# Transformer block: masked 16-head cross-attention, layer normalisation and feed-forward network

A Trainium2 kernel in raw Bass, and a series of changes to it. Each change is traced through the code, then its result is given.

In each part every engine runs a generator that walks windows of slots (48 in the attention part), and `due` tells it which item has which step in a slot, so several items are in flight at once. In the attention part the sync engine loads x and context chunks into `raw`. The scalar engine copies each chunk to a high part, the vector engine subtracts to get a low part, and the tensor engine combines the parts in three matmuls per step for keys, queries and values. Scores are formed once for row maxima in `max_ps` and once transposed in `st_ps` for the exponentials, and `side_by_side` interleaves the feed-forward part late in the run. Order between engines comes from semaphores such as `hi_done`, `lo_done`, `lin_step` and `max_read`, whose awaited counts are a fixed amount per item plus an index within the item, and `consts`, which counts the set-up writes once.

## The inputs

The reference program's inputs, by name, type and shape:

~~~text
x: float32 [16, 512, 512]
ctx_1024: float32 [16, 512, 512]
L0_xattn_Wq: float32 [512, 512]
L0_xattn_bq: float32 [512]
L0_xattn_Wk: float32 [512, 512]
L0_xattn_bk: float32 [512]
L0_xattn_Wv: float32 [512, 512]
L0_xattn_bv: float32 [512]
L0_xattn_Wo: float32 [512, 512]
L0_xattn_bo: float32 [512]
L0_xattn_ln1_g: float32 [512]
L0_xattn_ln1_b: float32 [512]
L0_xattn_W1: float32 [512, 2048]
L0_xattn_b1: float32 [2048]
L0_xattn_W2: float32 [2048, 512]
L0_xattn_b2: float32 [512]
L0_xattn_ln2_g: float32 [512]
L0_xattn_ln2_b: float32 [512]
~~~

## The kernel

This version passes the check below. Parts that the changes do not touch are left out, as marked.

~~~python
import numpy as np
import concourse.bass as bass
from concourse import mybir
from contextlib import ExitStack
F32 = mybir.dt.float32
F32R = mybir.dt.float32r
BF16 = mybir.dt.bfloat16
U32 = mybir.dt.uint32
F16 = mybir.dt.float16
ALU = mybir.AluOpType
ACT = mybir.ActivationFunctionType
AX_X = mybir.AxisListType.X
P = 128
HEADS = 16
MASKED = -1e30
LN_EPS = 1e-5
PROB_BITS = 10
NORM_BOUND = 24.0
HALF_TOP = 16384.0
SUM_TOP = 8192.0
BACK = 2
class Item:
    def __init__(self, n):
        self.n, self.parity = n, n % 2
def due(window, slot, slots, items, first, span=1):
    for back in range(BACK + 1):
        k = slot + slots * back - first
        if 0 <= k < span and 0 <= window - back < items:
            yield Item(window - back), k
def after_first(steps):
    return [(item, k) for item, k in steps if item.n]
def wait_for(eng, sem, per, item, c):
    if per * item.n + c > 0:
        eng.wait_ge(sem, per * item.n + c)
def side_by_side(first, second, start, pace):
    at = 0
    for _ in first:
        at += 1
        if at > start and (at - start) % pace == 0:
            next(second)
    for _ in second:
        pass
class Bounds:
    def __init__(self, nc, stack, w1, w2, b1, g1, be1):
        def sb(name, shape, dt=F32):
            return stack.enter_context(nc.sbuf_tensor(name, shape, dt))
        def sem(name):
            return stack.enter_context(nc.semaphore(name))
        self.w1, self.w2 = (w.rearrange("r (c n) -> (r c) n", n=512) for w in (w1, w2))
        self.pairs = w2.shape[0] // (2 * P)
        self.mixed_w2 = nc.dram_tensor("mixed_w2", [P, self.pairs, 7, 256], F32, kind="Internal").ap()
# ... lines 52 to 65 left out
        self.rows = nc.dram_tensor("scan_rows", [P, 4], F32, kind="Internal").ap()
# ... lines 67 to 76 left out
    def tiles(self, step):
        w, k = (self.w2, step) if step < self.pairs else (self.w1, step - self.pairs)
        return [w[(2 * k + n) * P:(2 * k + n + 1) * P, :] for n in (1, 0)]
    def column(self, step):
        return 1 if step < self.pairs else 0
def attention(nc, stack, xT, cT, weights, biases, ctx_rows, stored, load_first, load_vectors, bounds):
    B, D, S = xT.shape
    KT = D // P
    GROUPS = HEADS // 4
    HD = D // HEADS
    QT = S // P
    VW = 3 * HD + 2
    SLOTS = 12 * GROUPS
    SCALE = float(HD) ** -0.5
    PROB_BIAS = PROB_BITS * float(np.log(2.0))
    assert D == S == 512 and HD == 32 and B % 2 == 0 and B > BACK
    CTX_LOAD = 14
    CTX_SPLIT = 24
    X_LOAD = 28
    X_SPLIT = 37
    LIN = 32
    OUT = LIN + 4
    MAX_AT = LIN + 25
    ROW_AT = MAX_AT + 11
    ST_AT = ROW_AT + 6
    PV_AT = ST_AT + 3
    UNITS = [("v", 0), ("v", 1), ("k", 0), ("q", 0), ("v", 2), ("k", 1), ("q", 1), ("v", 3),
             ("k", 2), ("q", 2), ("k", 3), ("q", 3)]
    KQ_INDEX = {u: n for n, u in enumerate(u for u in UNITS if u[0] != "v")}
    GROUP_READY = {t: OUT + 4 * UNITS.index(("q", t)) + 1 for t in range(GROUPS)}
    FIRST_LOADS = LIN + 4 * UNITS.index(("v", QT - 1)) + 5 - SLOTS
    VECTOR_LOADS = GROUP_READY[GROUPS - 1] - SLOTS + 1
    SCAN_LOAD = 42
    SCAN_LOOK = SLOTS + 2
    MIX = SLOTS - 2
    MIX_STORE = SLOTS + 11
    SCANS = 2
    MAX_UNITS = [(0, (0, 1, 2, 3)), (1, (0, 1)), (1, (2, 3)), (2, (0,)), (2, (1,)), (2, (2,)), (2, (3,)),
                 (3, (0,)), (3, (1,)), (3, (2,)), (3, (3,))]
    NMAX = len(MAX_UNITS)
    ST_UNITS = [((0, 0),), ((1, 0), (3, 3 * P)), ((2, 0),)]
    ST_WIDTH = [4 * P, 4 * P, 2 * P]
    FIRST = ("v", "c", "k", "q")
    FIRST_SPLITS = {at: [(w, j) for j in range(KT)] for w, at in (("k", LIN + 1), ("q", LIN + 5))}
    FIRST_TURN = [("v", j // 2) if j % 2 == 0 else ("c", j // 2) for j in range(2 * KT)]
    SHARED_MOVES = 2
    NCHUNK = 2 * KT
    CONSTS = 5 + 3 + 3 + 2
    RAW = KT
    PROBS = 4
    def sem(name):
        return stack.enter_context(nc.semaphore(name))
    with ExitStack() as held:
        def sb(name, shape, dt):
            return held.enter_context(nc.sbuf_tensor(name, shape, dt))
        with ExitStack() as place:
            place.enter_context(nc.sbuf_tensor("first_at", [P, 4, KT, S], F32))
            first = place.enter_context(nc.sbuf_tensor("first", [P, len(FIRST), KT, S], F32))
# ... lines 135 to 139 left out
        W = {w: sb(f"w{w}", [P, 2, KT, D], F32R) for w in "vkq"}
        raw = sb("raw", [P, RAW, D], F32)
        V = sb("V", [P, 2, QT, HEADS, VW], BF16)
        vf = sb("vf", [P, D], F32)
        heads = sb("heads", [P, GROUPS, 2, 4, S], F32R)
        maxima = sb("maxima", [P, 2, QT, 4], F32)
        negmax_parts = sb("negmax_parts", [P, 2, 4, QT], F32)
        rows = sb("rows", [P, 2, 32], F32)
        osum = sb("osum", [P, QT, HD], F32)
        onorm = sb("onorm", [P, 2, QT, 4, HD], F32)
        bias = {"k": sb("bk", [P, GROUPS], F32), "q": sb("bq", [P, GROUPS], F32)}
        identb = sb("identb", [P, P], BF16)
        mask_q = sb("mask_q", [P, S], BF16)
        mask_q0 = sb("mask_q0", [P, P], BF16)
        mask_k = sb("mask_k", [P, 2, P], BF16)
        mask_k0 = sb("mask_k0", [P, 1, P], BF16)
        lin_ps = held.enter_context(nc.psum_tensor("lin_ps", [P, 2, 512], F32))
        max_ps = held.enter_context(nc.psum_tensor("max_ps", [P, 2, 512], F32))
        st_ps = held.enter_context(nc.psum_tensor("st_ps", [P, 2, 512], F32))
        o_ps = held.enter_context(nc.psum_tensor("o_ps", [P, 2, 512], F32))
    consts = sem("consts")
    const_loaded = sem("const_loaded")
    first_rows = sem("first_rows")
# ... lines 163 to 176 left out
    neg_step = sem("neg_step")
    rows_ready = sem("rows_ready")
    rows_loaded = [sem(f"rows_loaded{i}") for i in range(2)]
    st_done = sem("st_done")
    exp_done = sem("exp_done")
    pl_done = sem("pl_done")
    pv_done = sem("pv_done")
    o_step = sem("o_step")
    o_out = sem("o_out")
    def chunk_of(kind, j):
        return {"c": 3 * KT, "x": 4 * KT}[kind] + j
    firsts = {"v": W["v"], "c": acts["c"], "k": W["k"], "q": W["q"]}
    def first_tile(kind):
        return FIRST.index(kind)
    def first_split(chunks, split_chunk):
        for kind, j in chunks:
            g = first_tile(kind)
            n = FIRST_TURN.index((kind, j)) if kind in "vc" else g * KT + j
            split_chunk(n, first_loaded[g * KT + j], first[:, g, j, :], firsts[kind][:, :, j, :])
    def heads_moves(t):
        for part in range(3):
            for i in range(4):
                four = stage[32 * i:32 * i + 32, t % 2, :, :, :].rearrange("p a b n -> p (a b) n")
                pick = (four[:, 0:3:2, :], four[:, 1:3, :], four[:, 0:4:3, :])[part]
                yield heads[32 * part:32 * part + 32, t, :, i, :].bitcast(F32), pick.bitcast(F32)
    def sync(sp):
# ... lines 203 to 210 left out
        for j in range(KT):
            sp.dma_start(raw[:, j, :], xT[0, j * P:(j + 1) * P, :]).then_inc(raw_loaded[j], 16)
        sp.wait_ge(consts, 1)
        sp.dma_start(ctx_rows.rearrange("(b s) d -> b s d", s=S)[:, 0, :],
                     onorm[0:B, 0, :, :, :].rearrange("p q h d -> p (q h d)")).then_inc(first_rows, 16)
        for src, at in bounds.small_at:
            sp.dma_start(bounds.small[:, at], src).then_inc(bounds.small_loaded, 16)
        def source(a, item, j):
            return a[item.n, j * P:(j + 1) * P, :]
        for window in range(B + BACK):
            for s in range(SLOTS):
                for item, _ in due(window, s, SLOTS, B, SCAN_LOAD):
                    for n, src in enumerate(bounds.tiles(item.n)):
                        wait_for(sp, lo_done, NCHUNK, item, chunk_of("x", n) + 1)
                        sp.dma_start(raw[:, n, :], src).then_inc(raw_loaded[n], 16)
                for item, _ in due(window, s, SLOTS, B, MIX_STORE):
                    if item.n < bounds.pairs:
                        blocks = raw[:, :, :].rearrange("p i (h n) -> p (i h) n", n=256)
                        wait_for(sp, bounds.mixed, 5, item, 5)
                        for at, src in ((slice(0, 2), blocks[:, 0:4:3, :]), (slice(2, 4), blocks[:, 1:3, :]),
                                        (slice(4, 7), blocks[:, 4:7, :])):
                            sp.dma_start(bounds.mixed_w2[:, item.n, at, :], src).then_inc(bounds.mix_stored, 16)
                if (window, s) == (B, SCAN_LOOK - SLOTS + 2):
                    sp.wait_ge(bounds.kept, B)
                    sp.dma_start(bounds.rows, bounds.top[:, :]).then_inc(bounds.spread, 16)
                    sp.wait_ge(bounds.spread, 16)
                    sp.dma_start(raw[:, 0, :], bounds.rows.rearrange("p c -> (p c)").rearrange("(a n) -> a n", a=1)
                                 .to_broadcast([P, 4 * P])).then_inc(bounds.gathered, 16)
                for t in range(GROUPS):
                    for item, _ in due(window, s, SLOTS, B, GROUP_READY[t]):
                        wait_for(sp, lin_out, len(UNITS), item, UNITS.index(("q", t)) + 1)
                        wait_for(sp, st_done, SLOTS, item, 12 * t + 12 - SLOTS)
                        for n, (dst, src) in enumerate(heads_moves(t)):
                            if item.n == 0 and t < SHARED_MOVES and n % 2:
                                continue
                            sp.dma_start(dst, src).then_inc(heads_loaded[t], 16)
                if (window, s) == (B, FIRST_LOADS):
                    sp.wait_ge(lin_step, SLOTS * (B - 1) + 4 * UNITS.index(("v", QT - 1)) + 4)
# ... lines 249 to 253 left out
                    load_vectors(sp)
                for j in range(KT):
                    for item, _ in after_first(due(window, s, SLOTS, B, CTX_LOAD + j)):
                        src = source(cT, item, j)
                        wait_for(sp, lo_done, NCHUNK, item, chunk_of("x", j) + 1 - NCHUNK)
                        if j < SCANS:
                            wait_for(sp, bounds.seen, SCANS, item, 2)
                        if item.n <= bounds.pairs:
                            wait_for(sp, bounds.mix_stored, 48, item, 0)
                        sp.dma_start(raw[:, j, :], src).then_inc(raw_loaded[j], 16)
                    for item, _ in after_first(due(window, s, SLOTS, B, X_LOAD + 2 * j)):
                        src = source(xT, item, j)
                        wait_for(sp, lo_done, NCHUNK, item, chunk_of("c", j) + 1)
                        sp.dma_start(raw[:, j, :], src).then_inc(raw_loaded[j], 16)
                for t in range(GROUPS):
                    for item, _ in due(window, s, SLOTS, B, PV_AT + 12 * t + 14):
                        f = t * P
                        dst = ctx_rows[item.n * S:(item.n + 1) * S, f:f + P]
                        dst = dst.rearrange("(q p) n -> p q n", p=P)
                        src = onorm[:, t % 2, :, :, :].rearrange("p q h d -> p q (h d)")
                        wait_for(sp, o_out, HEADS, item, 4 * t + 4)
                        sp.dma_start(dst[1:P, 0, :], src[1:P, 0, :]).then_inc(stored[t % 2], 16)
                        sp.dma_start(dst[:, 1:QT, :], src[:, 1:QT, :]).then_inc(stored[t % 2], 16)
                for t in range(GROUPS):
                    for item, _ in due(window, s, SLOTS, B, ROW_AT + 12 * t):
# ... lines 279 to 285 left out
    def gpsimd(pool):
        zeros = osum[:, 0:2, :].rearrange("p q d -> p (q d)").bitcast(BF16)
        pool.memset(onorm[0:B, 0, :, :, :].rearrange("p q h d -> p (q h d)"), 0.0).then_inc(consts, 1)
        pool.memset(osum[:, 0:2, :], 0.0).then_inc(consts, 1)
        pool.wait_ge(consts, 2)
        pool.memset(heads[96:98, :, 1, :, :].bitcast(F32), 1.0).then_inc(consts, 1)
        pool.wait_ge(consts, 3)
        pool.memset(V[:, :, :, :, 3 * HD:VW], 1.0).then_inc(consts, 1)
        pool.wait_ge(consts, 4)
        pool.affine_select(out=identb[:, :], in_=zeros, compare_op=ALU.not_equal, fill=1.0,
                           base=0, pattern=[[-1, P]], channel_multiplier=1).then_inc(consts, 1)
        pool.memset(mask_q[:, 0:S - P], 0.0).then_inc(consts, 1)
        pool.affine_select(out=mask_q[:, S - P:S], in_=zeros, compare_op=ALU.is_gt, fill=MASKED,
                           base=0, pattern=[[-1, P]], channel_multiplier=1).then_inc(consts, 1)
        pool.affine_select(out=mask_q0[:, :], in_=zeros, compare_op=ALU.is_gt, fill=MASKED,
                           base=0, pattern=[[-1, P]], channel_multiplier=1).then_inc(consts, 1)
        for tile, n in ((mask_k, 2), (mask_k0, 1)):
            for i in range(n):
                pool.affine_select(out=tile[:, i, :], in_=zeros, compare_op=ALU.is_gt, fill=MASKED,
                                   base=0, pattern=[[1, P]], channel_multiplier=-1).then_inc(consts, 1)
        pool.wait_ge(consts, CONSTS - 2)
        pool.memset(mask_q0[0:1, 0:1], 0.0).then_inc(consts, 1)
        pool.memset(mask_k0[0:1, :, 0:1], 0.0).then_inc(consts, 1)
        for window in range(B + BACK):
            for s in range(SLOTS):
                for item, k in due(window, s, SLOTS, B, ST_AT, SLOTS):
                    w = ST_WIDTH[k % 3]
                    wait_for(pool, exp_done, SLOTS, item, k + 1)
                    wait_for(pool, pv_done, SLOTS, item, k + 1 - 4)
                    pool.tensor_tensor(prob_lo[:, k % 4, 0:w], probs[:, k % PROBS, 0:w],
                                       prob_hi[:, k % 4, 0:w], ALU.subtract).then_inc(pl_done, 1)
                for n, (out, in0, op, in1) in enumerate(((4, 0, ALU.add, 1), (5, 2, ALU.add, 3), (6, 1, ALU.add, 2),
                                                         (0, 0, ALU.subtract, 2), (3, 3, ALU.subtract, 1))):
                    for item, _ in due(window, s, SLOTS, B, MIX + 3 * n):
# ... lines 320 to 322 left out
                        if n == 0:
                            for i in range(SCANS):
                                wait_for(pool, raw_loaded[i], 48, item, 32)
                            wait_for(pool, lo_done, NCHUNK, item, chunk_of("x", KT - 1) + 1)
                        if n == 3:
                            wait_for(pool, bounds.seen, SCANS, item, SCANS + 2)
# ... lines 329 to 333 left out
    def scalar(act):
        def split(item, kind, j):
            wait_for(act, raw_loaded[j], 48 if j < SCANS else 32, item, 16 if kind == "x" else 0)
            act.activation(acts[kind][:, 0, j, :], raw[:, j, :], ACT.Copy).then_inc(hi_done, 1)
        def split_first(n, loaded, src, parts):
            act.wait_ge(loaded, 16)
            act.activation(parts[:, 0, :], src, ACT.Copy).then_inc(hi_done, 1)
        first_split(FIRST_TURN, split_first)
        for window in range(B + BACK):
            for s in range(SLOTS):
                if window == 0:
                    first_split(FIRST_SPLITS.get(s, []), split_first)
                for n, (kind, t) in enumerate(UNITS):
                    if kind == "v":
# ... lines 348 to 353 left out
                        for item, _ in due(window, s, SLOTS, B, OUT + 4 * n + 1):
                            wait_for(act, lin_out, len(UNITS), item, n + 1)
                            act.activation(V[:, item.parity, t, :, 2 * HD:3 * HD],
                                           vf[:, :].rearrange("p (h d) -> p h d", d=HD), ACT.Copy
                                           ).then_inc(v_mid, 1)
                    else:
                        for item, _ in due(window, s, SLOTS, B, OUT + 4 * n):
                            wait_for(act, lin_step, SLOTS, item, 4 * n + 4)
                            wait_for(act, heads_loaded[(t - 2) % GROUPS], 192, item, 192 if t > 1 else 0)
                            if item.n == 0 and (kind, t) == ("k", 0):
                                act.wait_ge(const_loaded, 32)
                            act.activation(stage[:, t % 2, "qk".index(kind), 0, :], lin_ps[:, n % 2, :],
                                           ACT.Identity, bias=bias[kind][:, t:t + 1]).then_inc(kq_hi, 1)
                for t in range(SHARED_MOVES):
                    if s + SLOTS * window == GROUP_READY[t]:
                        act.wait_ge(lin_out, UNITS.index(("q", t)) + 1)
                        for n, (dst, src) in enumerate(heads_moves(t)):
                            if n % 2:
                                act.dma_start(dst, src).then_inc(heads_loaded[t], 16)
                for j in range(KT):
                    for item, _ in after_first(due(window, s, SLOTS, B, CTX_SPLIT + 2 * j)):
                        wait_for(act, lin_step, SLOTS, item, 4 * UNITS.index(("k", 3)) + j + 1 - SLOTS)
                        split(item, "c", j)
                    for item, _ in due(window, s, SLOTS, B, X_SPLIT + 2 * j):
                        wait_for(act, lin_step, SLOTS, item, 4 * UNITS.index(("q", 3)) + j + 1 - SLOTS)
                        split(item, "x", j)
                for item, k in due(window, s, SLOTS, B, ST_AT, SLOTS):
                    w = ST_WIDTH[k % 3]
                    wait_for(act, st_done, SLOTS, item, k + 1)
                    wait_for(act, pl_done, SLOTS, item, k + 1 - PROBS)
                    wait_for(act, pv_done, SLOTS, item, k + 1 - 4)
                    act.activation(probs[:, k % PROBS, 0:w], st_ps[:, k % 2, 0:w], ACT.Exp, bias=PROB_BIAS,
                                   scale=SCALE)
# ... lines 387 to 390 left out
    def vector(dve):
        def split(item, kind, j):
            wait_for(dve, hi_done, NCHUNK, item, chunk_of(kind, j) + 1)
            dve.tensor_tensor(acts[kind][:, 1, j, :], raw[:, j, :], acts[kind][:, 0, j, :], ALU.subtract
                              ).then_inc(lo_done, 1)
        def split_first(n, loaded, src, parts):
            dve.wait_ge(hi_done, n + 1)
            dve.tensor_tensor(parts[:, 1, :], src, parts[:, 0, :], ALU.subtract).then_inc(lo_done, 1)
        first_split(FIRST_TURN, split_first)
        dve.memset(bounds.top[:, 0:SCANS], 0.0).then_inc(bounds.cleared, 1)
        def scales(dve):
            w1, w2, b1, norm = (bounds.top[:, n:n + 1] for n in range(4))
            value, power, scale, evac = bounds.value, bounds.power, bounds.scale, bounds.evac
            dve.wait_ge(bounds.kept, B + 1)
            dve.tensor_scalar(value[:, 0:2], bounds.top[:, 0:2], 1e-12, None, ALU.max).then_inc(bounds.step, 1)
            dve.tensor_scalar(value[:, 2:3], norm, NORM_BOUND, 1e-12, ALU.mult, ALU.max).then_inc(bounds.step, 1)
            dve.tensor_scalar(evac[:, 0:1], norm, 2.0 * D, None, ALU.mult).then_inc(bounds.step, 1)
            dve.wait_ge(bounds.step, 3)
            dve.scalar_tensor_tensor(out=value[:, 3:4], in0=w1, scalar=evac[:, 0:1], in1=b1,
                                     op0=ALU.mult, op1=ALU.add).then_inc(bounds.step, 1)
            dve.wait_ge(bounds.step, 4)
            dve.tensor_scalar(value[:, 3:4], value[:, 3:4], 1e-12, None, ALU.max).then_inc(bounds.step, 1)
            dve.wait_ge(bounds.step, 5)
            dve.tensor_scalar(power[:, :].bitcast(U32), value[:, :].bitcast(U32), 0x7F800000, None, ALU.bitwise_and
                              ).then_inc(bounds.step, 1)
            dve.wait_ge(bounds.step, 6)
            dve.reciprocal(scale[:, :], power[:, :]).then_inc(bounds.step, 1)
            dve.wait_ge(bounds.step, 7)
            dve.tensor_scalar(scale[:, 0:4:2], scale[:, 0:4:2], HALF_TOP, None, ALU.mult).then_inc(bounds.step, 1)
            dve.tensor_scalar(scale[:, 1:4:2], scale[:, 1:4:2], SUM_TOP, None, ALU.mult).then_inc(bounds.step, 1)
            dve.wait_ge(bounds.step, 9)
            dve.tensor_tensor(evac[:, 0:1], scale[:, 0:1], scale[:, 2:3], ALU.mult).then_inc(bounds.step, 1)
            dve.tensor_tensor(evac[:, 1:2], scale[:, 1:2], scale[:, 3:4], ALU.mult).then_inc(bounds.step, 1)
            dve.wait_ge(bounds.step, 11)
            dve.reciprocal(evac[:, 2:4], evac[:, 0:2]).then_inc(bounds.step, 1)
            dve.wait_ge(bounds.step, 12)
            dve.tensor_tensor(evac[:, 0:1], evac[:, 2:3], scale[:, 3:4], ALU.mult).then_inc(bounds.ready, 1)
            dve.tensor_scalar(bounds.less[:, :], evac[:, 3:4], -1.0, None, ALU.mult).then_inc(bounds.ready, 1)
        for window in range(B + BACK):
            for s in range(SLOTS):
                if window == 0:
                    first_split(FIRST_SPLITS.get(s, []), split_first)
                if (window, s) == (0, SLOTS - 1):
                    dve.wait_ge(bounds.small_loaded, 16 * len(bounds.small_at))
                    for column, at in ((2, bounds.b1_part), (3, bounds.norm_part)):
                        dve.tensor_reduce(bounds.top[:, column:column + 1], bounds.small[:, at], AX_X, ALU.max,
                                          apply_absolute_value=True).then_inc(bounds.seen, 1)
                for item, _ in due(window, s, SLOTS, B, SCAN_LOOK):
                    for n in range(SCANS):
                        wait_for(dve, raw_loaded[n], 48, item, 32)
                    wait_for(dve, bounds.kept, 1, item, 0)
                    dve.tensor_reduce(bounds.part[:, :], raw[:, 0:SCANS, :].rearrange("p i n -> p (i n)"), AX_X, ALU.max,
                                      apply_absolute_value=True).then_inc(bounds.seen, SCANS)
                    wait_for(dve, bounds.seen, SCANS, item, SCANS + 2)
                    if item.n == 0:
                        dve.wait_ge(bounds.cleared, 1)
                    top = bounds.top[:, bounds.column(item.n):bounds.column(item.n) + 1]
                    dve.tensor_tensor(top, top, bounds.part[:, :], ALU.max).then_inc(bounds.kept, 1)
                if (window, s) == (B, SCAN_LOOK - SLOTS + 10):
                    dve.wait_ge(bounds.gathered, 16)
# ... lines 451 to 453 left out
                for h in range(HEADS):
                    t, i = h // 4, h % 4
                    o = o_ps[:, h % 2, 0:QT * VW].rearrange("p (q w) -> p q w", w=VW)
                    for item, _ in due(window, s, SLOTS, B, PV_AT + 3 * h + 3):
                        wait_for(dve, pv_done, SLOTS, item, 3 * h + 3)
                        wait_for(dve, o_out, HEADS, item, h)
                        dve.tensor_reduce(osum[:, :, :],
                                          o[:, :, 0:3 * HD].rearrange("p q (c d) -> p q d c", c=3),
                                          AX_X, ALU.add).then_inc(o_step, 1)
                        dve.reciprocal(o[:, :, 3 * HD], o[:, :, 3 * HD]).then_inc(o_step, 1)
                    for item, _ in due(window, s, SLOTS, B, PV_AT + 3 * h + 4):
# ... lines 465 to 472 left out
                for t in range(GROUPS):
                    for item, _ in due(window, s, SLOTS, B, ROW_AT + 12 * t):
                        wait_for(dve, max_read, NMAX * GROUPS, item, NMAX * (t + 1))
                        wait_for(dve, rows_ready, GROUPS, item, t)
                        by_head = maxima[:, t % 2, :, :].rearrange("p q h -> p h q")
# ... lines 478 to 481 left out
                                                 op0=ALU.mult, op1=ALU.subtract).then_inc(neg_step, 1)
                        wait_for(dve, neg_step, 2 * GROUPS, item, 2 * t + 2)
                        wait_for(dve, rows_loaded[t % 2], 128, item, 64 * (t // 2))
                        dve.transpose(rows[:, t % 2, :].bitcast(U32),
                                      negmax_parts[:, :, :, :].rearrange("p c h q -> p (c h q)").bitcast(U32)
                                      ).then_inc(rows_ready, 1)
                for j in range(KT):
                    for item, _ in after_first(due(window, s, SLOTS, B, CTX_SPLIT + 2 * j + 2)):
                        split(item, "c", j)
                    for item, _ in due(window, s, SLOTS, B, X_SPLIT + 2 * j + 2):
                        split(item, "x", j)
                for n, (kind, t) in enumerate(UNITS):
                    if kind == "v":
                        vr = vf[:, :].rearrange("p (h d) -> p h d", d=HD)
                        for item, _ in due(window, s, SLOTS, B, OUT + 4 * n):
                            wait_for(dve, v_hi, QT, item, t + 1)
                            wait_for(dve, v_lo, QT, item, t)
                            dve.tensor_tensor(vr, lin_ps[:, n % 2, :].rearrange("p (h d) -> p h d", d=HD),
                                              V[:, item.parity, t, :, HD:2 * HD], ALU.subtract
# ... lines 501 to 506 left out
                    else:
                        qk = "qk".index(kind)
                        for item, _ in due(window, s, SLOTS, B, OUT + 4 * n):
                            wait_for(dve, kq_hi, len(KQ_INDEX), item, KQ_INDEX[kind, t] + 1)
                            if item.n == 0 and (kind, t) == ("k", 0):
                                dve.wait_ge(const_loaded, 32)
# ... lines 513 to 515 left out
                for t in range(GROUPS):
                    for item, k in due(window, s, SLOTS, B, MAX_AT + 12 * t, 12):
                        if k < NMAX:
                            q, hs = MAX_UNITS[k]
                            n = NMAX * t + k
                            if k == 0:
                                wait_for(dve, rows_ready, GROUPS, item, t - 1)
                            wait_for(dve, max_done, NMAX * GROUPS, item, n + 1)
                            w = P * (q + 1)
                            scores = max_ps[:, (MAX_AT + 12 * t + k) % 2, 0:len(hs) * w]
                            scores = scores.rearrange("p (h n) -> p h n", n=w)
                            mask = mask_q[:, S - w:S] if q else mask_q0[:, :]
                            dve.sem_inc(max_passed, 1)
                            for a, h in enumerate(hs):
                                last = dve.tensor_tensor_reduce(
                                    out=scores[:, a, :], in0=scores[:, a, :], in1=mask, scale=1.0,
                                    scalar=MASKED, op0=ALU.add, op1=ALU.max, accum_out=maxima[:, t % 2, q, h:h + 1])
                            last.then_inc(max_read, 1)
                yield
    def tensor(pe):
        def scores_for_max(item, t, k):
            q, hs = MAX_UNITS[k]
            bank = (MAX_AT + 12 * t + k) % 2
            n = NMAX * t + k
            if item.n == 0 and (t, k) == (0, 0):
                pe.wait_ge(consts, CONSTS)
            if k == 0:
                wait_for(pe, heads_loaded[t], 192, item, 192)
            wait_for(pe, max_read, NMAX * GROUPS, item, (n, n - 2)[k] if k < 2 else n - 1)
            w = P * (q + 1)
            for a, i in enumerate(hs):
                last = pe.matmul(max_ps[:, bank, a * w:(a + 1) * w], heads[0:96, t, 0, i, q * P:(q + 1) * P],
                                 heads[0:96, t, 1, i, 0:w], start=(a == 0), stop=(a == len(hs) - 1),
                                 skip_group_check=True)
            last.then_inc(max_done, 1)
        def linear(window, s):
            for n, (kind, t) in enumerate(UNITS):
                a = acts["x" if kind == "q" else "c"]
                for item, j in due(window, s, SLOTS, B, LIN + 4 * n, 4):
                    first = item.n == 0
                    if n == 0 and first:
                        pe.wait_ge(lo_done, FIRST_TURN.index(("c", j)) + 1)
                    elif n in (0, UNITS.index(("q", 0))):
                        wait_for(pe, lo_done, NCHUNK, item, chunk_of("cx"[n > 0], j) + 1)
                    elif first and (kind, t) == ("k", 0) and j == 0:
                        pe.wait_ge(lo_done, 3 * KT)
                    if j == 0:
                        wait_for(pe, lin_out, len(UNITS), item, n - 1)
                    for m, (aw, aa) in enumerate(((0, 0), (0, 1), (1, 0))):
                        if kind == "v":
                            last = pe.matmul(lin_ps[:, n % 2, :], a[:, aw, j, t * P:(t + 1) * P],
                                             W[kind][:, aa, j, :], start=(j == 0 and m == 0),
                                             stop=(j == KT - 1 and m == 2))
                        else:
                            last = pe.matmul(lin_ps[:, n % 2, :], W[kind][:, aw, j, t * P:(t + 1) * P],
                                             a[:, aa, j, :], start=(j == 0 and m == 0),
                                             stop=(j == KT - 1 and m == 2))
                    last.then_inc(lin_step, 1)
        def maximum_scores(window, s):
            for t in range(GROUPS):
                for item, k in due(window, s, SLOTS, B, MAX_AT + 12 * t, 12):
                    if k < NMAX:
                        scores_for_max(item, t, k)
# ... lines 579 to 611 left out
        def masks(window, s, opens):
            for item, k in due(window, s, SLOTS, B, ST_AT, SLOTS):
                unit = ST_UNITS[k % 3]
                tiles = st_ps[:, k % 2, :].rearrange("p (c n) -> p c n", n=P)[:, 0:KT:unit[-1][1] // P or KT, :]
                if opens:
                    wait_for(pe, exp_done, SLOTS, item, k + 1 - 2)
                last = pe.matmul(tiles, identb[:, :], mask_k[:, 0:len(unit), :] if k % 3 else mask_k0[:, :, :],
                                 start=opens, stop=not opens, skip_group_check=True)
                if not opens:
                    last.then_inc(st_done, 1)
# ... lines 622 to 650 left out
    def __init__(self, sync, gpsimd, scalar, vector, tensor):
        self.sync, self.gpsimd, self.scalar, self.vector, self.tensor = sync, gpsimd, scalar, vector, tensor
FRONT_VECTORS = ("bo", "g1", "be1")
BACK_VECTORS = ("b2", "g2", "be2")
class Early:
    def __init__(self, nc, stack, d):
        self.FIRST, self.RAW, self.U = 4, 6, 2
        with ExitStack() as place:
            def sb(name, shape, dt=F32):
                return place.enter_context(nc.sbuf_tensor(name, shape, dt))
# ... lines 661 to 666 left out
        self.stored = [stack.enter_context(nc.semaphore(f"stored{i}")) for i in range(2)]
        self.raw_loaded = [stack.enter_context(nc.semaphore(f"w_loaded{i}")) for i in range(self.RAW)]
        self.o_loaded = [stack.enter_context(nc.semaphore(f"o_loaded{u}")) for u in range(self.U)]
        self.x_loaded = stack.enter_context(nc.semaphore("x_loaded"))
        self.columns_loaded = stack.enter_context(nc.semaphore("columns_loaded"))
        self.front_loaded = stack.enter_context(nc.semaphore("front_loaded"))
        self.back_loaded = stack.enter_context(nc.semaphore("back_loaded"))
    def load_blocks(self, sp, u, rows, loaded):
        for b in range(P // 32):
            src = rows.rearrange("(a t) (j b f) -> b t j a f", t=32, f=32, b=P // 32)[b]
            dst = self.o_in[32 * b:32 * b + 32, u, :].rearrange("t (j a f) -> t j a f", f=32, a=P // 32)
            sp.dma_start(dst, src).then_inc(loaded[u], 16)
    def load_tokens(self, sp, ctx_rows, x):
        for u in range(self.U):
            self.load_blocks(sp, u, ctx_rows[u * P:(u + 1) * P, :], self.o_loaded)
        sp.dma_start(self.x_in[:, :, :], x.rearrange("(u p) n -> p u n", p=P)).then_inc(self.x_loaded, 16)
    def load_first(self, sp, ctx_rows, x, wo, columns):
        T = self.U * P
        for n in range(self.FIRST):
            sp.dma_start(self.raw[:, n, :], wo[n * P:(n + 1) * P, :]).then_inc(self.raw_loaded[n], 16)
        self.load_tokens(sp, ctx_rows[0:T, :], x[0:T, :])
        for tile, src in columns:
            sp.dma_start(tile[:, :], src).then_inc(self.columns_loaded, 16)
    def load_vectors(self, sp, vectors):
        for names, loaded in ((FRONT_VECTORS, self.front_loaded), (BACK_VECTORS, self.back_loaded)):
            for v in names:
                src = vectors[v].rearrange("(a n) -> a n", a=1)
                sp.dma_start(self.vec[v][:, :], src.to_broadcast([P, src.shape[1]])).then_inc(loaded, 16)
def feed(nc, stack, ctx_rows, x, wo, w1, w2, b1c, bvc, early, out, bounds, before):
    N, D = x.shape
    FF = w1.shape[1]
    KT, FT = D // P, FF // P
    U = early.U
    T = U * P
    CHUNKS = N // T
    SLOTS = FT
    assert early.FIRST == KT
    assert D == 512 and FT == 16 and N % T == 0 and CHUNKS % 2 == 0 and CHUNKS > BACK
    LOAD = 0
    ADD_BO = 2
    OTR = 2
    PROJ = 5
    RES = 6
# ... lines 710 to 716 left out
    STORE = RES2 + 9
    W1Q = FF // 512
    RAW = early.RAW
    PAIRS = FT // 2
    PRODUCTS = 7
    HALVES = ((0, 1, 2, 3), (4, 5, 6))
    HS = 4
    HF = 3
    def sem(name):
        return stack.enter_context(nc.semaphore(name))
# ... lines 727 to 729 left out
    x1_rows = nc.dram_tensor("x1_rows", [T, D], F32, kind="Internal").ap()
    with ExitStack() as held:
        def sb(name, shape, dt=F32):
            return held.enter_context(nc.sbuf_tensor(name, shape, dt))
        def skip(name, nbytes):
            sb(name, [P, nbytes], mybir.dt.uint8)
# ... lines 736 to 759 left out
        front = held.enter_context(nc.psum_tensor("front", [P, 2, 512], F32))
        h_ps = held.enter_context(nc.psum_tensor("h_ps", [P, 2, 512], F32))
        acc = held.enter_context(nc.psum_tensor("acc", [P, 4, 512], F32))
# ... lines 763 to 807 left out
    def w1_chunks(f):
        return KT + order.index(("w1", 4 * (f // (FT // W1Q)) + KT - 1)) + 1
    def w2_chunks(p):
        return KT + order.index(("w2", (PRODUCTS * (p + 1) - 1) // 2)) + 1
    def heads_group(n):
        last = 2 * n + 1
        end = 13824 + 7168 * (last // PRODUCTS) + 512 * (PRODUCTS + last % PRODUCTS + 1)
        return min((end - 1) // 16384, 4)
    def split_slot(n):
        return n if n < KT else PROJ + (n - KT) * 2 // 3
    def raw_slot(n):
        k = n % RAW
        return raw[:, k, :] if k < early.FIRST else more_raw[:, k - early.FIRST, :]
    def part_of(n, part):
        if n >= KT and order[n - KT][0] == "w2":
            return chunks[n][1][part]
        return chunks[n][1][:, part, :]
    def raw_of(n):
        if n >= KT and order[n - KT][0] == "w2":
            return raw_slot(n).rearrange("p (h n) -> p h n", h=2)
        return raw_slot(n)
    def weights_due(window, slot, behind=0):
        if window <= BACK:
            return [n for n in range(len(chunks)) if split_slot(n) + behind == slot + SLOTS * window]
        return []
    LNS = 2 * U + 4
# ... lines 834 to 837 left out
    BV_AT = PROJ - 1
    bv_parts = turned[:, 1, :, :, 0:P]
    def sync(sp):
        def token_rows(a, item):
            return a[item.n * T:(item.n + 1) * T, :]
# ... lines 843 to 906 left out
        def root(norm, item):
            wait_for(act, ln_var[norm], 1, item, 1)
            act.activation(sd[:, norm, :], ve[:, norm, :], ACT.Sqrt).then_inc(ln_sd[norm], 1)
# ... lines 910 to 974 left out
        def statistics(norm, item, u, tile):
            dve.bn_stats(stats[:, norm, u, :], tile).then_inc(ln_step[norm], 1)
        def variance(norm, item, tiles):
            wait_for(dve, ln_step[norm], LNS, item, U)
            dve.tensor_copy(gate[:, norm, :], stats[:, norm, 0, 0:1]).then_inc(ln_step[norm], 1)
            for u in range(U):
                dve.bn_aggr(mv[:, norm, u, :], stats[:, norm, u, :]).then_inc(ln_step[norm], 1)
            wait_for(dve, ln_step[norm], LNS, item, 2 * U + 1)
            dve.tensor_scalar(ve[:, norm, :], mv[:, norm, :, 1], LN_EPS, None, ALU.add).then_inc(ln_var[norm], 1)
            for u, tile in enumerate(tiles):
                dve.scalar_tensor_tensor(out=tile, in0=tile, scalar=mv[:, norm, u, 0:1],
                                         in1=vec[f"g{norm + 1}"][:, :], op0=ALU.subtract, op1=ALU.mult
                                         ).then_inc(ln_scaled[norm], 1)
# ... lines 988 to 1166 left out
INPUTS = ["xT", "cT", "x", "Wq", "Wk", "Wv", "Wo", "W1", "W2", "bq", "bk", "bv", "b1",
          "bo", "g1", "be1", "b2", "g2", "be2"]
FEED_AFTER = 38
FEED_PACE = 2
def build(nc, a, out):
    tokens, d = a["x"].shape
    ctx_rows = nc.dram_tensor("ctx_rows", [tokens, d], F32, kind="Internal").ap()
    vectors = {v: a[v] for v in FRONT_VECTORS + BACK_VECTORS}
    with ExitStack() as stack:
        bounds = Bounds(nc, stack, a["W1"], a["W2"], a["b1"], a["g1"], a["be1"])
        b1c = stack.enter_context(nc.sbuf_tensor("b1c", list(a["b1"].shape), F32))
        bvc = stack.enter_context(nc.sbuf_tensor("bvc", list(a["bv"].shape), F32))
# ... lines 1179 to 1186 left out
        def _(sp):
            side_by_side(one.sync(sp), two.sync(sp), one.full_slots + FEED_AFTER, FEED_PACE)
        @block.gpsimd
        def _(pool):
            side_by_side(one.gpsimd(pool), two.gpsimd(pool), one.full_slots + FEED_AFTER, FEED_PACE)
        @block.scalar
        def _(act):
            side_by_side(one.scalar(act), two.scalar(act), one.full_slots + FEED_AFTER, FEED_PACE)
        @block.vector
        def _(dve):
            side_by_side(one.vector(dve), two.vector(dve), one.full_slots + FEED_AFTER, FEED_PACE)
        @block.tensor
        def _(pe):
            side_by_side(one.tensor(pe), two.tensor(pe), one.full_slots + FEED_AFTER, FEED_PACE)
def kernel(**inputs):
    import concourse.bacc as bacc
    from concourse.bass_utils import run_bass_kernel_spmd
    def given(name):
        return np.asarray(inputs[name])
    def columns(v):
        return v.reshape(-1, P).T
# ... lines 1208 to 1217 left out
    for name in INPUTS:
        arrays["in_" + name] = np.ascontiguousarray(layout[name])
        args[name] = nc.dram_tensor("in_" + name, arrays["in_" + name].shape, F32, kind="ExternalInput").ap()
    out = nc.dram_tensor("out", [b * s, d], F32, kind="ExternalOutput").ap()
# ... lines 1222 to 1225 left out
~~~

## The check

Each version is built for the chip and then run in the instruction-level simulator with its race detector on. The run must end, and the outputs must be finite and agree with the reference within bounds. A version can fail by a data race (a PSUM bank conflict among them), a semaphore race, a deadlock, NaN or inf, wrong values, a read of memory that it has not written, or a refusal by the build. The simulator fills memory that was never written with NaN and refuses most reads of bytes that still belong to an earlier tile.

## Change 1, to the kernel above

~~~diff
--- before.py
+++ after.py
@@ -121,7 +121,7 @@
     FIRST_TURN = [("v", j // 2) if j % 2 == 0 else ("c", j // 2) for j in range(2 * KT)]
     SHARED_MOVES = 2
     NCHUNK = 2 * KT
-    CONSTS = 5 + 3 + 3 + 2
+    CONSTS = 5 + 6 + 3 + 2
     RAW = KT
     PROBS = 4
     def sem(name):
@@ -150,7 +150,7 @@
         bias = {"k": sb("bk", [P, GROUPS], F32), "q": sb("bq", [P, GROUPS], F32)}
         identb = sb("identb", [P, P], BF16)
         mask_q = sb("mask_q", [P, S], BF16)
-        mask_q0 = sb("mask_q0", [P, P], BF16)
+        mask_q0 = sb("mask_q0", [P, 4, P], BF16)
         mask_k = sb("mask_k", [P, 2, P], BF16)
         mask_k0 = sb("mask_k0", [P, 1, P], BF16)
         lin_ps = held.enter_context(nc.psum_tensor("lin_ps", [P, 2, 512], F32))
@@ -297,14 +297,15 @@
         pool.memset(mask_q[:, 0:S - P], 0.0).then_inc(consts, 1)
         pool.affine_select(out=mask_q[:, S - P:S], in_=zeros, compare_op=ALU.is_gt, fill=MASKED,
                            base=0, pattern=[[-1, P]], channel_multiplier=1).then_inc(consts, 1)
-        pool.affine_select(out=mask_q0[:, :], in_=zeros, compare_op=ALU.is_gt, fill=MASKED,
-                           base=0, pattern=[[-1, P]], channel_multiplier=1).then_inc(consts, 1)
+        for i in range(4):
+            pool.affine_select(out=mask_q0[:, i, :], in_=zeros, compare_op=ALU.is_gt, fill=MASKED,
+                               base=0, pattern=[[-1, P]], channel_multiplier=1).then_inc(consts, 1)
         for tile, n in ((mask_k, 2), (mask_k0, 1)):
             for i in range(n):
                 pool.affine_select(out=tile[:, i, :], in_=zeros, compare_op=ALU.is_gt, fill=MASKED,
                                    base=0, pattern=[[1, P]], channel_multiplier=-1).then_inc(consts, 1)
         pool.wait_ge(consts, CONSTS - 2)
-        pool.memset(mask_q0[0:1, 0:1], 0.0).then_inc(consts, 1)
+        pool.memset(mask_q0[0:1, :, 0:1], 0.0).then_inc(consts, 1)
         pool.memset(mask_k0[0:1, :, 0:1], 0.0).then_inc(consts, 1)
         for window in range(B + BACK):
             for s in range(SLOTS):
@@ -524,11 +525,14 @@
                             w = P * (q + 1)
                             scores = max_ps[:, (MAX_AT + 12 * t + k) % 2, 0:len(hs) * w]
                             scores = scores.rearrange("p (h n) -> p h n", n=w)
-                            mask = mask_q[:, S - w:S] if q else mask_q0[:, :]
+                            if q == 0:
+                                dve.tensor_reduce(maxima[:, t % 2, q, :], scores, AX_X, ALU.max
+                                                  ).then_inc(max_read, 1)
+                                continue
                             dve.sem_inc(max_passed, 1)
                             for a, h in enumerate(hs):
                                 last = dve.tensor_tensor_reduce(
-                                    out=scores[:, a, :], in0=scores[:, a, :], in1=mask, scale=1.0,
+                                    out=scores[:, a, :], in0=scores[:, a, :], in1=mask_q[:, S - w:S], scale=1.0,
                                     scalar=MASKED, op0=ALU.add, op1=ALU.max, accum_out=maxima[:, t % 2, q, h:h + 1])
                             last.then_inc(max_read, 1)
                 yield
@@ -543,9 +547,12 @@
                 wait_for(pe, heads_loaded[t], 192, item, 192)
             wait_for(pe, max_read, NMAX * GROUPS, item, (n, n - 2)[k] if k < 2 else n - 1)
             w = P * (q + 1)
+            if q == 0:
+                pe.matmul(max_ps[:, bank, :], identb[:, :], mask_q0[:, :, :], start=True, stop=False,
+                          skip_group_check=True)
             for a, i in enumerate(hs):
                 last = pe.matmul(max_ps[:, bank, a * w:(a + 1) * w], heads[0:96, t, 0, i, q * P:(q + 1) * P],
-                                 heads[0:96, t, 1, i, 0:w], start=(a == 0), stop=(a == len(hs) - 1),
+                                 heads[0:96, t, 1, i, 0:w], start=(q > 0 and a == 0), stop=(a == len(hs) - 1),
                                  skip_group_check=True)
             last.then_inc(max_done, 1)
         def linear(window, s):
~~~

The causal mask of the first query block is now laid into `max_ps` by a matmul of `identb` with a four-wide `mask_q0`, and the vector engine only reduces. Two things are to be checked: whether every score matmul of that unit adds onto the mask product in its `max_ps` bank, and whether `CONSTS` equals the increments of `consts` that the gpsimd stream now makes.

`MAX_UNITS[0]` is `(0, (0, 1, 2, 3))`, so `w` is 128 and the four score matmuls cover columns 0 to 511 of `max_ps[:, bank, :]`, which is one 2 KiB bank. The mask matmul stands after the `max_read` wait, which at `k` 0 asks for all `n` earlier units of the item. It writes those 512 columns on 128 partitions with `start=True`.

The PSUM page of the Trainium skill says that such a matmul clears the bank's written bits and sets those of its output, and that a later matmul without the flag adds where the bit is set. With `q` at 0, `start=(q > 0 and a == 0)` is false four times. Every score product therefore adds onto the mask.

On gpsimd, `consts` rises by 4 through the memset of `V`, by 1 for `identb`, 2 for `mask_q`, 4 for `mask_q0` and 3 for `mask_k` and `mask_k0`. That is 14, equal to `CONSTS - 2`. The two closing memsets make 16, which is `5 + 6 + 3 + 2`, and `scores_for_max` waits for all 16 before its first mask product. The new reduce still raises `max_read` once for the unit. It skips `dve.sem_inc(max_passed, 1)`, and no printed line waits for `max_passed`.

Verdict: it passes the check.

Result: the version passed the check.

## Change 2, to the kernel above

~~~diff
--- before.py
+++ after.py
@@ -93,7 +93,8 @@
     CTX_LOAD = 14
     CTX_SPLIT = 24
     X_LOAD = 28
-    X_SPLIT = 37
+    X_SPLIT = 33
+    FIRST_X_SPLIT = 37
     LIN = 32
     OUT = LIN + 4
     MAX_AT = LIN + 25
@@ -183,6 +184,10 @@
     pv_done = sem("pv_done")
     o_step = sem("o_step")
     o_out = sem("o_out")
+    def x_splits(window, slot, j, behind=0):
+        rest = after_first(due(window, slot, SLOTS, B, X_SPLIT + 2 * j + behind))
+        first = due(window, slot, SLOTS, 1, FIRST_X_SPLIT + 2 * j + behind)
+        return [item for item, _ in (*rest, *first)]
     def chunk_of(kind, j):
         return {"c": 3 * KT, "x": 4 * KT}[kind] + j
     firsts = {"v": W["v"], "c": acts["c"], "k": W["k"], "q": W["q"]}
@@ -374,7 +379,7 @@
                     for item, _ in after_first(due(window, s, SLOTS, B, CTX_SPLIT + 2 * j)):
                         wait_for(act, lin_step, SLOTS, item, 4 * UNITS.index(("k", 3)) + j + 1 - SLOTS)
                         split(item, "c", j)
-                    for item, _ in due(window, s, SLOTS, B, X_SPLIT + 2 * j):
+                    for item in x_splits(window, s, j):
                         wait_for(act, lin_step, SLOTS, item, 4 * UNITS.index(("q", 3)) + j + 1 - SLOTS)
                         split(item, "x", j)
                 for item, k in due(window, s, SLOTS, B, ST_AT, SLOTS):
@@ -488,7 +493,7 @@
                 for j in range(KT):
                     for item, _ in after_first(due(window, s, SLOTS, B, CTX_SPLIT + 2 * j + 2)):
                         split(item, "c", j)
-                    for item, _ in due(window, s, SLOTS, B, X_SPLIT + 2 * j + 2):
+                    for item in x_splits(window, s, j, 2):
                         split(item, "x", j)
                 for n, (kind, t) in enumerate(UNITS):
                     if kind == "v":
~~~

The splits of x chunks move from slot 37 to slot 33 for every item but the first, through a helper `x_splits` that the scalar and vector streams share. Two things are to be checked: whether `hi_done` and `lo_done` still rise in the order that `chunk_of` counts, and whether the `lin_step` wait before each earlier split still protects `acts["x"]` and can be met.

In window 0 the scalar stream raises `hi_done` to 8 with `FIRST_TURN`, to 12 with the k chunks at slot 33 and to 16 with the q chunks at slot 37. `first_split` stands above the x loop in the slot body, so x chunks follow as 17 to 20 at slots 37, 39, 41 and 43. `chunk_of("x", j) + 1` is 17 + j. The vector stream splits q at 37 and x, two slots behind the scalar stream, at 39 to 45, so `lo_done` has the same order. For item n above 0, c splits run at 24 to 30 and x splits at 33 to 39, giving 8n + 13 + j and 8n + 17 + j, as awaited.

The `lin_step` wait asks for 48(n - 1) + 45 + j. That is step j of unit `("q", 3)` of item n - 1, the last unit to read chunk j of `acts["x"]`, and the slot does not enter into it.

The tensor engine has that step at slot 28 + j of window n, ahead of 33 + 2j. The copy's other wait, on `raw_loaded[j]`, is met by the x load at slot 28 + 2j. Its first wait for item n's x chunks is unit `("q", 0)` at slot 44, so no circle arises.

Verdict: it passes the check.

Result: the version passed the check.

## Change 3, on top of change 1

~~~diff
--- before.py
+++ after.py
@@ -121,7 +121,7 @@
     FIRST_TURN = [("v", j // 2) if j % 2 == 0 else ("c", j // 2) for j in range(2 * KT)]
     SHARED_MOVES = 2
     NCHUNK = 2 * KT
-    CONSTS = 5 + 6 + 3 + 2
+    CONSTS = 5 + 3 + 3 + 2
     RAW = KT
     PROBS = 4
     def sem(name):
~~~

The constant `CONSTS` goes from 16 to 13, while the instructions that increment `consts` stay as they are. Two things are to be checked: whether the gpsimd wait for `CONSTS - 2` covers every `affine_select` whose output the last two memsets overwrite, and whether the wait for `CONSTS` in `scores_for_max` covers every write to the masks that the tensor engine reads.

In issue order the increments of `consts` are 1 to 4 for `onorm`, `osum`, `heads` and `V`, 5 for `identb`, 6 and 7 for `mask_q`, 8 to 11 for `mask_q0`, 12 and 13 for `mask_k`, 14 for `mask_k0`, and 15 and 16 for the closing memsets. `pool.wait_ge(consts, CONSTS - 2)` now opens at 11. That covers the four selects under the `mask_q0` memset. The select that fills `mask_k0` is increment 14, so `pool.memset(mask_k0[0:1, :, 0:1], 0.0)` overwrites its output with no semaphore between them: a data race.

On a chip, core 0 serves partition 0 in both instructions and, by the GPSIMD page of the Trainium skill, starts the second as soon as it finishes its share of the first, so that page names no hazard for this pair; it breaks the check's rule.

`pe.wait_ge(consts, CONSTS)` opens at 13, leaving 14 to 16 uncovered. Among them is the memset of `mask_q0`, which the first mask matmul reads. This second fault is real on a chip too, but the Pool memset needs only 11 and is met first.

Verdict: it fails with a data race.

Result: the version failed with a data race.

~~~text
RaceCondition: Single-core race (core 0)
WRITE(mask_k0) without proper synchronization with prior op WRITE(mask_k0) which is Pool instruction #19, but this WRITE is only synchronized with Pool instructions through #16.
Prior Instruction I-2999 :  PL TensorScalarAffineSelect out=[dt.bfloat16@mask_k0_set:[[128, 128], [1, 128]]] in=[R[Pool_val_-246811958_3000], dt.bfloat16@osum_set:[[256, 128], [1, 128]]] base=0 pattern=[[1, 128]] channel_multiplier=-1 compare_op=AluOpType.is_gt fill_value=nan  update:S[consts]++1
Current Instruction I-3004 :  PL Memset out=[dt.bfloat16@mask_k0_set:[[128, 1], [1, 1]]] mode=Const constant=0  update:S[consts]++1
~~~

## Change 4, on top of change 2

~~~diff
--- before.py
+++ after.py
@@ -379,7 +379,7 @@
                     for item, _ in after_first(due(window, s, SLOTS, B, CTX_SPLIT + 2 * j)):
                         wait_for(act, lin_step, SLOTS, item, 4 * UNITS.index(("k", 3)) + j + 1 - SLOTS)
                         split(item, "c", j)
-                    for item in x_splits(window, s, j):
+                    for item, _ in due(window, s, SLOTS, B, X_SPLIT + 2 * j):
                         wait_for(act, lin_step, SLOTS, item, 4 * UNITS.index(("q", 3)) + j + 1 - SLOTS)
                         split(item, "x", j)
                 for item, k in due(window, s, SLOTS, B, ST_AT, SLOTS):
~~~

The scalar stream takes its x splits from `due` at `X_SPLIT` for all items, the first included, while the vector stream keeps `x_splits`. Two things are to be checked: whether the `hi_done` count that `split_first` awaits on the vector engine implies that its q chunk is written, and whether the count from `chunk_of("x", j)` implies the same for `acts["x"]`.

`split_first` on the vector engine waits for `n + 1` with `n` equal to `g * KT + j`. For q, `first_tile` gives 3, so the waits are 13, 14, 15 and 16. The scalar stream's `hi_done` order for item 0 is 8 from `FIRST_TURN`, 9 to 12 from the k chunks at slot 33, then x chunk 0 at slot 33 as 13 and x chunk 1 at slot 35 as 14. The q chunks at slot 37 are 15 to 18, and x chunks 2 and 3 are 19 and 20.

The vector engine's q splits stand at slot 37, ahead of its own x splits, which `x_splits` with `behind` 2 puts at 39 and later. Its wait for 13 is thus met by x chunk 0, while q chunk 0 is the fifteenth write. The subtract then reads `parts[:, 0, :]` of `W["q"]` unordered against the scalar copy that writes it.

For x the awaited counts are 17 to 20 and the positions are 13, 14, 19 and 20, so each count implies its chunk and `acts["x"]` is covered. The version races on the high part of `W["q"]`.

Verdict: it fails with a data race.

Result: the version failed with a data race.

~~~text
RaceCondition: Single-core race (core 0)
READ(wq) without proper synchronization with prior op WRITE(wq) which is Activation instruction #16, but this READ is only synchronized with Activation instructions through #15.
Prior Instruction I-6701 : ACT Activation wait:S[first_loaded12]>=16 out=[dt.float32r@wq_set:[[4096, 128], [1, 512]]] in=[dt.float32@first_set+6144:[[8192, 128], [1, 512]], 0, 1, 0] func=ActivationFunctionType.Copy  update:S[hi_done]++1
Current Instruction I-14575 : DVE TensorTensor wait:S[hi_done]>=13 out=[dt.float32r@wq_set+2048:[[4096, 128], [1, 512]]] in=[dt.float32@first_set+6144:[[8192, 128], [1, 512]], dt.float32r@wq_set:[[4096, 128], [1, 512]]] op=AluOpType.subtract  update:S[lo_done]++1
~~~

## Change 5, to the kernel above

~~~diff
--- before.py
+++ after.py
@@ -93,7 +93,8 @@
     CTX_LOAD = 14
     CTX_SPLIT = 24
     X_LOAD = 28
-    X_SPLIT = 37
+    X_SPLIT = 33
+    FIRST_X_SPLIT = 37
     LIN = 32
     OUT = LIN + 4
     MAX_AT = LIN + 25
~~~

`X_SPLIT` goes from 37 to 33 for all items on both the scalar and vector streams, and a constant `FIRST_X_SPLIT` is added that nothing reads. Two things are to be checked: whether each `hi_done` count awaited for the first item's q and x chunks implies that the named chunk is written, and whether the `lo_done` counts awaited in `linear` cover the chunks its matmuls read.

With x splits at 33 + 2j on the scalar engine, item 0's `hi_done` order is 8 from `FIRST_TURN`, k as 9 to 12, x chunks 0 and 1 as 13 and 14, q as 15 to 18, then x chunks 2 and 3 as 19 and 20. The vector engine awaits 13 to 16 for q and 17 to 20 for x. Each x count reaches its chunk, but every q count falls two short.

The vector engine's x chunk 0 split is at slot 35, before its q splits at 37, and waits for 17. That count already implies q chunks 0, 1 and 2, at 15, 16 and 17. For q chunk 3 the wait is 16 and the write is the eighteenth, so the subtract reads `parts[:, 0, :]` of `W["q"]` unordered against the scalar copy.

`lo_done` rises as k 9 to 12, x chunk 0 as 13, q as 14 to 17 and x chunks 1 to 3 as 18 to 20. `linear` awaits 12 for k and 17 + j for unit `("q", 0)`, so its chunks are covered. The data race on `W["q"]` remains.

Verdict: it fails with a data race.

Result: the version failed with a data race.

~~~text
RaceCondition: Single-core race (core 0)
READ(wq) without proper synchronization with prior op WRITE(wq) which is Activation instruction #19, but this READ is only synchronized with Activation instructions through #18.
Prior Instruction I-6707 : ACT Activation wait:S[first_loaded15]>=16 out=[dt.float32r@wq_set+1536:[[4096, 128], [1, 512]]] in=[dt.float32@first_set+7680:[[8192, 128], [1, 512]], 0, 1, 0] func=ActivationFunctionType.Copy  update:S[hi_done]++1
Current Instruction I-14583 : DVE TensorTensor wait:S[hi_done]>=16 out=[dt.float32r@wq_set+3584:[[4096, 128], [1, 512]]] in=[dt.float32@first_set+7680:[[8192, 128], [1, 512]], dt.float32r@wq_set+1536:[[4096, 128], [1, 512]]] op=AluOpType.subtract  update:S[lo_done]++1
~~~
